# Causal ALiBi attention scaled by an octonion ternary gated feed-forward, plus residual

A Trainium2 kernel in raw Bass, and a series of changes to it. Each change is traced through the code, then its result is given.

The kernel runs three blocks on all engines, ordered by explicit semaphores. The first projects q, k and v into DRAM scratch and runs the gated feed-forward for the first chunks of 512 tokens. The second runs that feed-forward for the last chunk, with the first row maxima beside it, and 16 groups of four heads: SP loads Q, K and V into three slots, PE and DVE find the row maxima through three PSUM banks, PE writes scores into banks 0 to 3, ACT exponentiates them into five `probs` slots, and PE accumulates products in bank 6. `interleave` fixes where PE's maximum tiles fall among scores and products. The third block normalises, projects, multiplies by the gate and adds the residual.

## The inputs

The reference program's inputs, by name, type and shape:

~~~text
L0_attn_x: float32 [2, 1024, 512]
L0_attn_w_qkv: float32 [1536, 512]
L0_attn_b_qkv: float32 [1536]
L0_attn_w_out: float32 [512, 512]
L0_attn_b_out: float32 [512]
L0_ffn_w_gate: float32 [8, 170, 64]
L0_ffn_w_up: float32 [8, 170, 64]
L0_ffn_w_down: float32 [8, 64, 170]
~~~

## The kernel

This version passes the check below. Parts that the changes do not touch are left out, as marked.

~~~python
import concourse.bass as bass
from concourse import mybir
from contextlib import ExitStack
B, S, D, H = 2, 1024, 512, 32
HD = D // H
T = B * S
P = 128
KT = D // P
CH = 512
NCH = T // CH
TT = CH // P
OC = 8
HO, DO = 1366 // OC, D // OC
HID = OC * HO
HT = -(-HID // P)
GRP = HO // 2
EPS = 1e-5
TRIPLES = [(1, 2, 3), (1, 4, 5), (1, 7, 6), (2, 4, 6), (2, 5, 7), (3, 4, 7), (3, 6, 5)]
QH = 4
NQ = H // QH
QUADS = B * NQ
KB = S // P
TERM_Q = [0, 0, 1, 1, 0, 2]
TERM_K = [0, 1, 0, 1, 2, 0]
ROWS_QK = HD * len(TERM_Q)
ROWS_MAX = ROWS_QK + 3
ROWS_ALL = ROWS_MAX + 3
SLOTS = 3
INV_SCALE = 4.0
MASKED = -1.0e9 * INV_SCALE
X_SCALE = 256.0
H_SCALE = 2.0 ** -19
def octonion():
    by = [[None] * OC for _ in range(OC)]
    by[0][0] = (0, 1.0)
    for i in range(1, OC):
        by[i][i] = (0, 1.0)
# ... lines 38 to 44 left out
OCT = octonion()
QK0, V0, GU0, DN0 = 0, 2 * KT, 2 * KT + TT, 2 * KT + TT + 2 * HT
TILES = DN0 + TT
LAST = NCH - 1
LN_AT = [1, 2, 3, 6, 7]
LN_STEPS = 4 + 4 + 1 + 4 + 4
NSIG = 3
# ... lines 52 to 62 left out
MRING = 3
MAXT = max_tiles()
NMAX = len(MAXT)
NITEM = NMAX + 1
ROWS_AT = 2
# ... lines 68 to 73 left out
STEPS = steps()
NST = len(STEPS)
COLS = [sum(w for _, _, w in blocks) for _, blocks in STEPS]
DIAG = [n for n, (c, blocks) in enumerate(STEPS) if blocks[0][0] >= 4 * c]
ENDS = [max(n for n, st in enumerate(STEPS) if st[0] == c) for c in range(S // CH)]
LEAD = 11
LAG = 3
PSLOTS = 5
def position(u, i):
    if isinstance(u, int) and u == 0:
        at = i - (i > ROWS_AT)
        return at, at % MRING
    if isinstance(u, int) and u == QUADS:
        return QUADS * NITEM - 1, (QUADS * NITEM - 1) % MRING
    return u * NITEM - 1 + i, (i - 1) % MRING
def interleave(first, ahead, lead):
    main = []
    for n in range(NST):
        main += [("scores", 0, (n, pair), 2 * COLS[n] + 2 * P * len(STEPS[n][1]) * (n in DIAG)) for pair in range(2)]
        if n >= LAG:
            main.append(("products", 0, n - LAG, 4 * COLS[n - LAG]))
        elif not first:
            main.append(("products", -1, NST + n - LAG, 4 * COLS[NST + n - LAG]))
    items = [(1, i) for i in range(LEAD, NITEM)] if ahead else []
    items += [(2, i) for i in (range(LEAD) if lead else [ROWS_AT])] if ahead else []
    cost = [P if i == ROWS_AT else MAXT[i - (i > ROWS_AT)][2] * MAXT[i - (i > ROWS_AT)][4] + 64 for _, i in items]
    whole, done, out, spent = sum(m[3] for m in main), 0, [], 0
    for m in main:
        out.append(m[:3])
        done += m[3]
        while items and (spent + cost[0] / 2) * whole <= done * (sum(cost) + spent):
            spent += cost.pop(0)
            out.append(("maximum", *items.pop(0)))
    return out + [("maximum", *x) for x in items]
def program(nc, x, w_qkv, b_qkv, w_out, b_out, w_gate, w_up, w_down, alibi, out):
    f32, f32r, bf16, f16 = mybir.dt.float32, mybir.dt.float32r, mybir.dt.bfloat16, mybir.dt.float16
    ALU, ACT, AX = mybir.AluOpType, mybir.ActivationFunctionType, mybir.AxisListType
    q_scr = nc.dram_tensor("q_scr", [B, 3, D, S], bf16, kind="Internal").ap()
    k_scr = nc.dram_tensor("k_scr", [B, 3, D, S], bf16, kind="Internal").ap()
    v_scr = nc.dram_tensor("v_scr", [T, D], f32, kind="Internal").ap()
    g_scr = nc.dram_tensor("g_scr", [T, D], f32, kind="Internal").ap()
    o_scr = nc.dram_tensor("o_scr", [B, 2, NQ, P, CH], f32, kind="Internal").ap()
    r_scr = nc.dram_tensor("r_scr", [B, 2, NQ, QH, CH], f32, kind="Internal").ap()
    xf = x.rearrange("b s d -> (b s) d")
    outf = out.rearrange("b s d -> (b s) d")
    top = ExitStack()
    with top:
        def alloc(stack, name, shape, dt):
            return stack.enter_context(nc.sbuf_tensor(name, shape, dt))
        def sem(name):
            return top.enter_context(nc.semaphore(name))
        psum = top.enter_context(nc.psum_tensor("psum", [P, 8, CH], f32))
# ... lines 126 to 131 left out
        OH = alloc(top, "OH", [P, KT, D], f32r)
        OL = alloc(top, "OL", [P, KT, D], f32r)
        ffn = ExitStack()
        top.enter_context(ffn)
        MG = alloc(ffn, "MG", [P, KT, 2, HID], f16)
        MD = alloc(ffn, "MD", [P, HT, D], f16)
# ... lines 138 to 142 left out
        NG, ND = 2 * 2 * OC * DO, OC * HO
        GN = shared[0:GRP, 0:NG].rearrange("p (w g j d) -> p w g j d", w=2, g=2, j=OC)
        DN = shared[:, NG:NG + ND].rearrange("p (j d) -> p j d", j=OC)
# ... lines 146 to 185 left out
        g_stored = [sem(f"g_stored{i}") for i in range(2)]
        def evacuated(c, p):
            return c * TILES + TILES + p + 1
        def pe_gated(pe, c, bank, free, beside):
            for t in range(HT):
                for w in range(2):
                    p, n = GU0 + 2 * t + w, hidden_rows(t)
                    free(c, p)
                    for kt in range(KT):
                        wt = MG[:, kt, w, t * P:t * P + n]
                        nc.tensor.matmul(bank(p)[0:n], wt, X16H[:, kt, :], start=(kt == 0), stop=False)
                        last = nc.tensor.matmul(bank(p)[0:n], wt, X16L[:, kt, :], start=False, stop=(kt == KT - 1))
                    last.then_inc(tile_done, 1)
                    beside(p)
            for t in range(TT):
                p, tok = DN0 + t, slice(t * P, (t + 1) * P)
                free(c, p)
                for k in range(HT):
                    n = hidden_rows(k)
                    if t == 0:
                        pe.wait_ge(hl_done, c * HT + k + 1)
                    nc.tensor.matmul(bank(p), HHs[0:n, k, tok], MD[0:n, k, :], start=(k == 0), stop=False)
                    last = nc.tensor.matmul(bank(p), HLs[0:n, k, tok], MD[0:n, k, :], start=False, stop=(k == HT - 1))
                last.then_inc(tile_done, 1)
                beside(p)
        def act_gated(act, c, bank, beside):
            def high(t):
                n = hidden_rows(t)
                act.wait_ge(evac_done, evacuated(c, GU0 + 2 * t + 1))
                nc.scalar.activation(HHs[0:n, t, :], hid[t % NSIG][0:n], ACT.Identity).then_inc(hh_done, 1)
            for t in range(HT):
                p, n = GU0 + 2 * t, hidden_rows(t)
                act.wait_ge(tile_done, c * TILES + p + 1)
                if t >= NSIG:
                    act.wait_ge(hl_done, c * HT + t - NSIG + 1)
# ... lines 221 to 225 left out
            for t in range(TT):
                p = DN0 + t
                act.wait_ge(tile_done, c * TILES + p + 1)
                if t >= NSIG:
                    act.wait_ge(evac_done, evacuated(c, p - NSIG))
                nc.scalar.activation(hid[(HT + t) % NSIG][:], bank(p), ACT.Sigmoid, scale=ffn_scale[:, 0:1]).then_inc(sig_done, 1)
                beside(p)
        def dve_gated(dve, c, bank, beside):
            for t in range(HT):
                p, n, h = GU0 + 2 * t, hidden_rows(t), hid[t % NSIG]
                dve.wait_ge(sig_done, c * (HT + TT) + t + 1)
                nc.vector.tensor_tensor(h[0:n], bank(p)[0:n], h[0:n], ALU.mult).then_inc(evac_done, 1)
                beside(p)
                dve.wait_ge(tile_done, c * TILES + p + 2)
                dve.wait_ge(evac_done, evacuated(c, p))
                nc.vector.scalar_tensor_tensor(out=h[0:n], in0=bank(p + 1)[0:n], scalar=H_SCALE, in1=h[0:n],
                                               op0=ALU.mult, op1=ALU.mult).then_inc(evac_done, 1)
                beside(p + 1)
            for t in range(TT):
# ... lines 245 to 249 left out
        def pool_gated(pool, c):
            for t in range(HT):
                n = hidden_rows(t)
                pool.wait_ge(hh_done, c * HT + t + 1)
                nc.gpsimd.tensor_tensor(HLs[0:n, t, :], hid[t % NSIG][0:n], HHs[0:n, t, :], ALU.subtract).then_inc(hl_done, 1)
        def sp_gated(sp, c):
            for t in range(TT):
                sp.wait_ge(evac_done, evacuated(c, DN0 + t))
                sp.dma_start(g_scr[bass.ds(c * CH + t * P, P), :], g_stage[t % 2][:]).then_inc(g_stored[t % 2], 16)
        one = ExitStack()
        with one:
            WH = alloc(one, "WH", [P, KT, 3 * D], f32r)
            WL = alloc(one, "WL", [P, KT, 3 * D], f32r)
            XH = alloc(one, "XH", [P, KT, CH], f32r)
            XL = alloc(one, "XL", [P, KT, CH], f32r)
# ... lines 265 to 267 left out
            NMDN = OC // 2 * ND
# ... lines 269 to 289 left out
            NWT = 4 * KT
            NTT = 4
            RING = 6
# ... lines 293 to 354 left out
            def _(sp):
                def load_weight(og):
                    src = w_qkv[og * D:(og + 1) * D, :] if og < 3 else w_out
                    sp.dma_start(wslot[og % 2], src.rearrange("(t p) d -> p t d", p=P)).then_inc(w_loaded[og % 2], 16)
                def store_qkv(c):
                    for m in range(2 * KT):
                        scr = q_scr if m < KT else k_scr
                        sp.wait_ge(q3_done, c * 2 * KT + m + 1)
                        sp.dma_start(scr[bass.ds(c // 2, 1), :, (m % KT) * P:(m % KT + 1) * P, bass.ds(c % 2 * CH, CH)].rearrange("a r p t -> p (a r) t"),
                                     qk_stage[m % 2][:]).then_inc(qk_stored[m % 2], 16)
                    for t in range(TT):
                        sp.wait_ge(evac_done, evacuated(c, V0 + t))
                        sp.dma_start(v_scr[bass.ds(c * CH + t * P, P), :], v_stage[t % 2][:]).then_inc(v_stored[t % 2], 16)
                def chunk(c):
                    sp.wait_ge(xt_done, c * KT + KT)
                    sp.dma_start(xin[:], xf[bass.ds((c + 1) * CH, CH), :].rearrange("(t p) d -> p t d", p=P)).then_inc(x_loaded, 16)
                    store_qkv(c)
                    sp_gated(sp, c)
                sp.dma_start(xin[:], xf[0:CH, :].rearrange("(t p) d -> p t d", p=P)).then_inc(x_loaded, 16)
                load_weight(0)
                load_weight(1)
                for og in (2, 3):
                    sp.wait_ge(wt_done, (og - 1) * KT)
                    load_weight(og)
                with sp.Fori(0, LAST) as c:
                    chunk(c)
                store_qkv(LAST)
                for i in range(2):
                    sp.wait_ge(qk_stored[i], NCH * KT * 16 + 16)
                    sp.wait_ge(v_stored[i], NCH * TT // 2 * 16 + 16)
            @block.gpsimd
            def _(pool):
                for w, src in enumerate((w_gate, w_up)):
                    for g in range(2):
                        pool.dma_start(GN[:, w, g], src[:, g * GRP:(g + 1) * GRP, :].rearrange("j p d -> p j d")
                                       ).then_inc(ffn_loaded, 16)
                for r in range(2):
                    pool.dma_start(DN[DO * r:DO * (r + 1)], w_down.rearrange("j o d -> o j d")).then_inc(ffn_loaded, 16)
                pool.dma_start(bq_col[:], b_qkv[0:2 * D].rearrange("(t p) -> p t", p=P),
                               allow_slow_non_contiguous=True).then_inc(bias_loaded, 16)
                pool.dma_start(bv_row[:], b_qkv[2 * D:3 * D].partition_broadcast(P)).then_inc(bias_loaded, 16)
                nc.gpsimd.memset(identf[:], 0.0).then_inc(s_const, 1)
                nc.gpsimd.memset(identb[:], 0.0).then_inc(s_const, 1)
                nc.gpsimd.memset(causal[:], 0.0).then_inc(s_const, 1)
                nc.gpsimd.memset(ones[:], 1.0).then_inc(s_const, 1)
                pool.wait_ge(s_const, 4)
                nc.gpsimd.affine_select(out=identf[:], in_=identf[:], compare_op=ALU.not_equal, fill=1.0, base=0,
                                        pattern=[[-1, P]], channel_multiplier=1).then_inc(s_const, 1)
                nc.gpsimd.affine_select(out=identb[:], in_=identb[:], compare_op=ALU.not_equal, fill=1.0, base=0,
                                        pattern=[[-1, P]], channel_multiplier=1).then_inc(s_const, 1)
                nc.gpsimd.affine_select(out=causal[:], in_=causal[:], compare_op=ALU.is_ge, fill=MASKED, base=0,
                                        pattern=[[-1, P]], channel_multiplier=1).then_inc(s_const, 1)
                nc.gpsimd.memset(primer[:, 0:1], 0.0).then_inc(evac_done, TILES)
                for i in range(2):
                    for n, ring in enumerate((qk_stored, v_stored, g_stored)):
                        nc.gpsimd.memset(primer[:, 1 + 3 * i + n:2 + 3 * i + n], 0.0).then_inc(ring[i], 16)
                def third(c):
                    for m in range(2 * KT):
                        pool.wait_ge(q2_done, c * 2 * KT + m + 1)
                        nc.gpsimd.tensor_tensor(qk_stage[m % 2][:, 2, :], rest[m % 2][:], qk_stage[m % 2][:, 1, :],
                                                ALU.subtract).then_inc(q3_done, 1)
                third(0)
                pool.wait_ge(mdn_done, OC * OC)
                pool_gated(pool, 0)
                with pool.Fori(1, LAST) as c:
                    third(c)
                    pool_gated(pool, c)
                third(LAST)
# ... lines 423 to 479 left out
            def _(dve):
# ... lines 481 to 522 left out
                nc.vector.tensor_reduce(asum[0:DO, 2:3], DN[0:DO].rearrange("p j d -> p (j d)"), AX.X, ALU.add,
                                        apply_absolute_value=True).then_inc(asum_done, 2)
                for n in range(NWT):
                    dve.wait_ge(wh_done, n + 1)
# ... lines 527 to 548 left out
                for k in range(OC):
                    for i in range(OC):
                        j, sign = OCT[k][i]
                        rows = slice(DO * (i % 2), DO * (i % 2 + 1))
                        last = nc.vector.tensor_scalar(MG[rows, i // 2, :, k * HO:(k + 1) * HO], TTs[rows, :, j, :], sign, None, ALU.mult)
                    last.then_inc(mg_done, 1)
                dve_gated(dve, 0, bank_of, beside_of(0))
                with dve.Fori(1, LAST) as c:
# ... lines 557 to 560 left out
            def _(pe):
                def free(c, p):
                    pe.wait_ge(evac_done, emptied(c, p))
                def qk(c):
                    pe.wait_ge(xl_done, c * 2 * KT + 2 * KT)
                    for m in range(2 * KT):
                        cols = slice(m * P, (m + 1) * P)
                        free(c, QK0 + m)
                        for kt in range(KT):
                            nc.tensor.matmul(bank_of(QK0 + m), WH[:, kt, cols], XH[:, kt, :], start=(kt == 0), stop=False)
                            nc.tensor.matmul(bank_of(QK0 + m), WH[:, kt, cols], XL[:, kt, :], start=False, stop=False)
                            last = nc.tensor.matmul(bank_of(QK0 + m), WL[:, kt, cols], XH[:, kt, :], start=False, stop=(kt == KT - 1))
                        last.then_inc(tile_done, 1)
                def v(c):
                    for t in range(TT):
                        tok, cols = slice(t * P, (t + 1) * P), slice(2 * D, 3 * D)
                        free(c, V0 + t)
                        for kt in range(KT):
                            nc.tensor.matmul(bank_of(V0 + t), XH[:, kt, tok], WH[:, kt, cols], start=(kt == 0), stop=False)
                            nc.tensor.matmul(bank_of(V0 + t), XH[:, kt, tok], WL[:, kt, cols], start=False, stop=False)
                            last = nc.tensor.matmul(bank_of(V0 + t), XL[:, kt, tok], WH[:, kt, cols], start=False, stop=(kt == KT - 1))
                        last.then_inc(tile_done, 1)
                def beside_of(c):
                    def beside(p):
# ... lines 585 to 594 left out
                for n in range(NWT):
# ... lines 596 to 600 left out
                    for t in range(TT):
                        last = nc.tensor.transpose(banks[2 + n % RING][:, t * P:(t + 1) * P], wslot[og % 2][:, t, kt * P:(kt + 1) * P], identf[:])
                    last.then_inc(wt_done, 1)
                pe.wait_ge(asum_done, 3)
                pe.wait_ge(xl_done, 2 * KT)
                nc.tensor.matmul(banks[0][:, 0:3], ones[:], asum[:], start=True, stop=True).then_inc(mean_ready, 1)
                pe.wait_ge(wl_done, NWT)
                qk(0)
                pe.wait_ge(tern_gu, 2)
                for n in range(NTT):
# ... lines 611 to 614 left out
                    for jj in range(OC // 2):
                        for g in range(2):
                            at = (jj * 2 + g) * (GRP + 1)
                            for r in range(2):
                                last = nc.tensor.transpose(dst[DO * r:DO * (r + 1), at:at + GRP],
                                                           gtern[:, w, g, jq * (OC // 2) + jj, :], identb[0:GRP, 0:GRP])
                    last.then_inc(tt_done, 1)
                v(0)
                mdn = MDn.rearrange("p k i d -> p k (i d)")
                later = beside_of(0)
                def transpose_down(m):
# ... lines 626 to 628 left out
                    for k in range(OC // 2):
                        last = nc.tensor.transpose(dst[0:hidden_rows(m), k * P:(k + 1) * P],
                                                   mdn[:, k, m * P:m * P + hidden_rows(m)], identb[:])
                    last.then_inc(mdt_done, 1)
                def beside(p):
                    if GU0 <= p < DN0:
# ... lines 635 to 651 left out
        two = ExitStack()
        with two:
            Qs = [alloc(two, f"Qs{i}", [P, QH, S], bf16) for i in range(SLOTS)]
            Ks = [alloc(two, f"Ks{i}", [P, QH, S], bf16) for i in range(SLOTS)]
            Vs = [alloc(two, f"Vs{i}", [P, KB, 2 * QH * HD], f32) for i in range(SLOTS)]
            probs = [alloc(two, f"probs{i}", [P, QH, CH], f32) for i in range(PSLOTS - 1)]
            probs.append(X16[:].rearrange("p a k t -> p (a k t)").bitcast(f32).rearrange("p (h t) -> p h t", h=QH))
            mx = [alloc(two, f"mx{i}", [P, QH, KB], f32) for i in range(2)]
            mx2 = [alloc(two, f"mx2{i}", [P, QH, KB // 2], f32) for i in range(2)]
            mrest = alloc(two, "mrest", [P, QH * KB], f32)
            mparts = alloc(two, "mparts", [P, 3, QH * KB], bf16)
            mrows = alloc(two, "mrows", [3 * QH * KB, P], bf16)
            osum = [alloc(two, f"osum{i}", [P, CH], f32) for i in range(2)]
            stack_ones = sem("stack_ones")
            v_ones = sem("v_ones")
            stacked = [sem(f"stacked{i}") for i in range(SLOTS)]
            max_filled = sem("max_filled")
            max_read = sem("max_read")
            max_step = sem("max_step")
            m_stacked = sem("m_stacked")
            s_filled = sem("s_filled")
            exp_done = sem("exp_done")
            pv_done = sem("pv_done")
            o_copied = sem("o_copied")
            o_stored = [sem(f"o_stored{i}") for i in range(2)]
            NLOAD = 2 * len(TERM_Q) + 2
            MSTEP = 5
            s_bank = [psum[:, 0:2, :], psum[:, 2:4, :]]
            m_bank = [banks[4], banks[5], banks[7]]
            pv_bank = banks[6]
            gated_banks = [banks[i] for i in (0, 1, 2, 3, 6)]
            FRING = len(gated_banks)
            early = [(0, i) for i in range(NITEM) if i != ROWS_AT] + [(1, i) for i in range(LEAD)]
            EARLY_FROM, EARLY_GU, EARLY_DN = 6, 2, 5
            def gated_bank(p):
                return gated_banks[(p - GU0) % FRING]
            def early_beside(p):
                def before(p):
                    gu = min(max(p - GU0 - EARLY_FROM, 0), 2 * HT - EARLY_FROM)
                    return gu * EARLY_GU + max(p - DN0, 0) * EARLY_DN
                return early[before(p):] if p == TILES - 1 else early[before(p):before(p + 1)]
            def stack_uses(t, s):
                return ((t - s) // SLOTS + 1) * NLOAD * 16
            block = two.enter_context(nc.Block())
            @block.sync
            def _(sp):
                def load(t, s, free):
                    if free:
                        sp.wait_ge(s_filled, (t - SLOTS) * (2 * NST) + 2 * NST)
                    b, hq = t // NQ, t % NQ
                    for n, (qp, kp) in enumerate(zip(TERM_Q, TERM_K)):
                        rows = slice(n * HD, (n + 1) * HD)
                        for dst, scr, part in ((Qs, q_scr, qp), (Ks, k_scr, kp)):
                            sp.dma_start(dst[s][rows], scr[bass.ds(b, 1), part, bass.ds(hq * (QH * HD), QH * HD)].rearrange("a (h d) t -> d (a h) t", d=HD)
                                         ).then_inc(stacked[s], 16)
                    if not free:
                        sp.wait_ge(stack_ones, 2 * SLOTS)
                    sp.dma_start(Ks[s][ROWS_QK:ROWS_MAX], alibi[bass.ds(hq * QH, QH)].rearrange("h r t -> r h t")).then_inc(stacked[s], 16)
                    if free:
                        sp.wait_ge(pv_done, (t - SLOTS) * NST + NST + PSLOTS)
                    sp.dma_start(Vs[s][:, :, 0:QH * HD], v_scr[bass.ds(b * S, S), bass.ds(hq * (QH * HD), QH * HD)].rearrange("(k p) c -> p k c", p=P)
                                 ).then_inc(stacked[s], 16)
                def maximum(t, s):
                    sp.wait_ge(max_read, position(t + 1, ROWS_AT)[0] + 1 + MRING)
                    sp.dma_start(Qs[s][ROWS_MAX:ROWS_ALL], mrows[:]).then_inc(m_stacked, 16)
                def store(t, c):
                    sp.wait_ge(o_copied, t * 2 + c + 1)
                    sp.dma_start(o_scr[bass.ds(t // NQ, 1), c, bass.ds(t % NQ, 1)].rearrange("a b p t -> p (a b) t"), osum[c][:]
                                 ).then_inc(o_stored[c], 16)
                def step(t, s, ahead, lead):
                    if lead:
                        load(t + 2, (s + 2) % SLOTS, True)
                    store(t - 1, 1)
                    store(t, 0)
                    if ahead:
                        maximum(t + 1, (s + 1) % SLOTS)
                load(0, 0, False)
                load(1, 1, False)
                sp_gated(sp, LAST)
                load(2, 2, False)
                maximum(0, 0)
                store(0, 0)
                maximum(1, 1)
                with sp.Fori(0, 4) as g:
                    for s in range(SLOTS):
                        step(g * SLOTS + s + 1, (s + 1) % SLOTS, True, True)
                step(13, 1, True, True)
                step(14, 2, True, False)
                step(15, 0, False, False)
                store(15, 1)
                for c in range(2):
                    sp.wait_ge(o_stored[c], QUADS * 16 + 16)
                    sp.wait_ge(g_stored[c], NCH * TT // 2 * 16 + 16)
            @block.gpsimd
            def _(pool):
                for n, (ring, count) in enumerate(((exp_done, 2), (max_read, MRING), (pv_done, PSLOTS), (m_stacked, 16),
                                                   (o_stored[0], 16), (o_stored[1], 16))):
                    nc.gpsimd.memset(primer[:, n:n + 1], 0.0).then_inc(ring, count)
                for i in range(SLOTS):
                    nc.gpsimd.memset(Vs[i][:, :, QH * HD:], 1.0).then_inc(v_ones, 1)
                pool_gated(pool, LAST)
            @block.scalar
            def _(act):
                def step(t, first):
                    for n in range(NST):
                        for pair in range(2):
                            act.wait_ge(s_filled, t * (2 * NST) + 2 * n + pair + 1)
                            act.wait_ge(pv_done, t * NST + n + 1)
                            nc.scalar.activation(probs[n % PSLOTS][:, 2 * pair:2 * pair + 2, 0:COLS[n]], s_bank[pair][:, :, 0:COLS[n]],
                                                 ACT.Exp, scale=1.0 / INV_SCALE).then_inc(exp_done, 1)
                        if n == LAG - 1 and not first:
                            copy_out(t - 1, 1, ENDS[1])
                        if n == ENDS[0] + LAG:
                            copy_out(t, 0, ENDS[0])
                def copy_out(t, c, n):
                    act.wait_ge(pv_done, t * NST + n + 1 + PSLOTS)
                    act.wait_ge(o_stored[c], t * 16 + 16)
                    nc.scalar.activation(osum[c][:], pv_bank, ACT.Copy).then_inc(o_copied, 1)
                act_gated(act, LAST, gated_bank, lambda p: None)
                step(0, True)
                with act.Fori(0, 5) as g:
                    for i in range(3):
                        step(g * 3 + i + 1, False)
                copy_out(QUADS - 1, 1, ENDS[1])
            @block.vector
            def _(dve):
                def read_max(t, i, s):
                    at, bank = position(t, i)
                    dve.wait_ge(max_filled, at + 1)
                    if i == ROWS_AT:
                        dve.wait_ge(m_stacked, t * 16)
                        nc.vector.tensor_copy(mrows[:], m_bank[bank][0:3 * QH * KB, 0:P // 2].bitcast(bf16)).then_inc(max_read, 1)
                        return
                    qb, h, n, k0, keys = MAXT[i - (i > ROWS_AT)]
                    dst = mx[s][:, h:h + n, qb:qb + 1] if k0 == 0 else mx2[s][:, h:h + n, qb - 4:qb - 3]
                    nc.vector.tensor_reduce(dst, m_bank[bank][:, 0:n * keys].rearrange("p (n k) -> p n k", n=n), AX.X, ALU.max
                                            ).then_inc(max_read, 1)
                def parts(t, s):
                    dve.wait_ge(max_read, position(t, NITEM - 1)[0] + 1 + MRING)
                    nc.vector.tensor_tensor(mx[s][:, :, 4:8], mx[s][:, :, 4:8], mx2[s][:], ALU.max).then_inc(max_step, 1)
# ... lines 792 to 797 left out
                    dve.wait_ge(max_step, t * MSTEP + 3)
                    nc.vector.tensor_copy(mparts[:, 1, :], mrest[:]).then_inc(max_step, 1)
                    dve.wait_ge(max_step, t * MSTEP + 4)
                    nc.vector.tensor_tensor(mparts[:, 2, :], mrest[:], mparts[:, 1, :], ALU.subtract).then_inc(max_step, 1)
                def beside(p):
                    for t, i in early_beside(p):
                        read_max(t, i, t)
                        if (t, i) == (0, NITEM - 1):
                            parts(0, 0)
                for i in range(SLOTS):
                    nc.vector.memset(Qs[i][ROWS_QK:P], 1.0).then_inc(stack_ones, 1)
                    nc.vector.memset(Ks[i][ROWS_QK:P], 1.0).then_inc(stack_ones, 1)
                dve_gated(dve, LAST, gated_bank, beside)
                for i in range(LEAD, NITEM):
                    read_max(1, i, 1)
                parts(1, 1)
                with dve.Fori(1, QUADS // 2) as g:
                    for s in range(2):
                        for i in range(NITEM):
                            read_max(g * 2 + s, i, s)
                        parts(g * 2 + s, s)
                read_max(QUADS, ROWS_AT, 0)
            @block.tensor
            def _(pe):
                def fill_max(t, i, s):
                    at, bank = position(t, i)
                    if i == 0:
                        if isinstance(t, int) and t == 0:
                            pe.wait_ge(stack_ones, 2 * SLOTS)
                        pe.wait_ge(stacked[s], stack_uses(t, s))
                    pe.wait_ge(max_read, at + 1)
                    if i == ROWS_AT:
                        pe.wait_ge(max_step, t * MSTEP)
                        nc.tensor.transpose(m_bank[bank][0:3 * QH * KB, 0:P // 2].bitcast(bf16), mparts[:].rearrange("p r n -> p (r n)"), identb[:]
                                            ).then_inc(max_filled, 1)
                        return
                    qb, h, n, k0, keys = MAXT[i - (i > ROWS_AT)]
                    masked = k0 + keys == (qb + 1) * P
                    for hh in range(n):
                        dst = m_bank[bank][:, hh * keys:(hh + 1) * keys]
                        last = nc.tensor.matmul(dst, Qs[s][0:ROWS_MAX, h + hh, qb * P:(qb + 1) * P], Ks[s][0:ROWS_MAX, h + hh, k0:k0 + keys],
                                                start=True, stop=not masked)
                        if masked:
                            last = nc.tensor.matmul(dst[:, keys - P:keys], identb[:], causal[:], start=False, stop=True)
                    last.then_inc(max_filled, 1)
                def scores(t, n, pair, s):
                    c, blocks = STEPS[n]
                    pe.wait_ge(exp_done, t * (2 * NST) + 2 * n + pair + 1)
                    for h in range(2):
                        for kb, at, cols in blocks:
                            scored = nc.tensor.matmul(s_bank[pair][:, h, at:at + cols], Ks[s][0:ROWS_ALL, 2 * pair + h, kb * P:(kb + 1) * P],
                                                    Qs[s][0:ROWS_ALL, 2 * pair + h, (c + 1) * CH - cols:(c + 1) * CH], start=True, stop=n not in DIAG)
                            last = nc.tensor.matmul(s_bank[pair][:, h, at:at + P], causal[:], identb[:], start=False, stop=True) if n in DIAG else scored
                    last.then_inc(s_filled, 1)
                def products(t, n, s):
                    c, blocks = STEPS[n]
                    pe.wait_ge(exp_done, t * (2 * NST) + 2 * n + 2 + 2)
                    if blocks[0][0] == 0 and not (isinstance(t, int) and t == 0 and c == 0):
                        pe.wait_ge(o_copied, t * 2 + c)
                    for kb, at, cols in blocks:
                        for h in range(QH):
                            last = nc.tensor.matmul(pv_bank[32 * h:32 * h + 32, CH - cols:CH], Vs[s][:, kb, h::QH],
                                                    probs[n % PSLOTS][:, h, at:at + cols], start=(kb == 0), stop=(kb == 4 * c + 3))
                    last.then_inc(pv_done, 1)
                def step(t, s, ahead, lead):
                    pe.wait_ge(m_stacked, t * 16 + 32)
                    for kind, a, b in interleave(isinstance(t, int) and t == 0, ahead, lead):
                        if kind == "scores":
                            scores(t, *b, s)
                        elif kind == "products":
                            products(t + a, b, (s + a) % SLOTS)
                        else:
                            fill_max(t + a, b, (s + a) % SLOTS)
                def free(c, p):
                    if p - GU0 >= FRING:
                        pe.wait_ge(evac_done, evacuated(c, p - FRING))
                def beside(p):
                    for t, i in early_beside(p):
                        fill_max(t, i, t)
                pe_gated(pe, LAST, gated_bank, free, beside)
                pe.wait_ge(v_ones, SLOTS)
                step(0, 0, True, True)
                with pe.Fori(0, 4) as g:
                    for s in range(SLOTS):
                        step(g * SLOTS + s + 1, (s + 1) % SLOTS, True, True)
                step(13, 1, True, True)
                step(14, 2, True, False)
                step(15, 0, False, False)
                for n in range(NST - LAG, NST):
                    products(15, n, 0)
        ffn.close()
        three = ExitStack()
        with three:
# ... lines 891 to 894 left out
            AH = [alloc(three, f"AH{i}", [P, KT, CH], f32r) for i in range(2)]
            AL = [alloc(three, f"AL{i}", [P, KT, CH], f32r) for i in range(2)]
# ... lines 897 to 914 left out
            TOK_LOADS, SUM_LOADS = 2, 4 * KT
            block = three.enter_context(nc.Block())
            @block.sync
            def _(sp):
                sp.dma_start(den[:], o_scr.rearrange("b c q (h x d) t -> x d (b c q) h t", x=2, d=HD)[1, 0]).then_inc(den_loaded, 16)
                sp.dma_start(bo_row[:], b_out.partition_broadcast(P)).then_inc(bo_loaded, 16)
                sp.wait_ge(den_done, 1)
                sp.dma_start(r_scr.rearrange("b c q h t -> (b c q h) t"), den[:]).then_inc(rec_stored, 16)
                sp.wait_ge(rec_stored, 16)
                with sp.Fori(0, NCH // 2) as g:
                    for i in range(2):
                        sp.wait_ge(al_done, g * (2 * KT) + i * KT + KT)
                        for kt in range(KT):
                            for u in range(2):
                                rows = slice(QH * HD * u, QH * HD * (u + 1))
                                src = o_scr[bass.ds(g, 1), i, 2 * kt + u].rearrange("a (h x d) t -> x (a h) d t", x=2, d=HD)
                                sp.dma_start(num[i][rows, kt], src[0]).then_inc(sums_loaded[i], 16)
                                src = r_scr[bass.ds(g, 1), i, 2 * kt + u].rearrange("a h t -> (a h) t").unsqueeze(1)
                                sp.dma_start(rec[i][rows, kt], src.to_broadcast([QH, HD, CH])).then_inc(sums_loaded[i], 16)
                        sp.wait_ge(fin_done, g * (2 * TT) + i * TT + TT)
                        for dst, src in ((gate, g_scr), (xres, xf)):
                            sp.dma_start(dst[i][:], src[bass.ds(g * (2 * CH) + i * CH, CH), :].rearrange("(t p) d -> p t d", p=P)
                                         ).then_inc(tok_loaded[i], 16)
            @block.gpsimd
            def _(pool):
                for n, (ring, count) in enumerate(((al_done, 2 * KT), (fin_done, 2 * TT), (proj_read, 2 * TT), (proj_done, 2 * TT))):
                    nc.gpsimd.memset(primer[:, n:n + 1], 0.0).then_inc(ring, count)
                with pool.Fori(0, NCH // 2) as g:
                    for i in range(2):
                        for t in range(TT):
                            n = g * (2 * TT) + i * TT + t
                            pool.wait_ge(gated_done, n + 1)
                            nc.gpsimd.tensor_tensor(fin[:, bass.ds(n, 1), :].rearrange("p a d -> p (a d)"), scaled[t % 2][:], xres[i][:, t, :], ALU.add).then_inc(fin_done, 1)
                            pool.wait_ge(fin_done, n + 1 + 2 * TT)
                            pool.dma_start(outf[bass.ds(g * (2 * CH) + i * CH + t * P, P), :], fin[:, bass.ds(n, 1), :].rearrange("p a d -> p (a d)")).then_inc(fin_stored, 16)
                pool.wait_ge(fin_stored, NCH * TT * 16)
            @block.vector
            def _(dve):
                def prepare(c):
                    i = c % 2
                    dve.wait_ge(sums_loaded[i], (c // 2 + 1) * SUM_LOADS * 16)
                    for kt in range(KT):
                        nc.vector.tensor_tensor(num[i][:, kt, :], num[i][:, kt, :], rec[i][:, kt, :], ALU.mult).then_inc(att_done, 1)
                    for kt in range(KT):
                        dve.wait_ge(ah_done, c * KT + kt + 1)
                        nc.vector.tensor_tensor(AL[i][:, kt, :], num[i][:, kt, :], AH[i][:, kt, :].bitcast(f32), ALU.subtract).then_inc(al_done, 1)
                def finish(c):
                    i = c % 2
                    dve.wait_ge(tok_loaded[i], (c // 2 + 1) * TOK_LOADS * 16)
                    for t in range(TT):
                        n = c * TT + t
                        dve.wait_ge(proj_done, n + 1 + 2 * TT)
                        if n >= 2:
                            dve.wait_ge(fin_done, n - 1 + 2 * TT)
                        nc.vector.tensor_tensor(scaled[t % 2][:], banks[TT * i + t], bo_row[:], ALU.add).then_inc(proj_read, 1)
                        dve.wait_ge(proj_read, n + 1 + 2 * TT)
                        nc.vector.tensor_tensor(scaled[t % 2][:], scaled[t % 2][:], gate[i][:, t, :], ALU.mult).then_inc(gated_done, 1)
                dve.wait_ge(den_loaded, 16)
                nc.vector.reciprocal(den[:], den[:]).then_inc(den_done, 1)
                dve.wait_ge(bo_loaded, 16)
                prepare(0)
                for c in range(1, NCH):
                    prepare(c)
                    finish(c - 1)
                finish(NCH - 1)
            @block.scalar
            def _(act):
                with act.Fori(0, NCH // 2) as g:
                    for i in range(2):
                        act.wait_ge(proj_done, g * (2 * TT) + i * TT + TT)
                        for kt in range(KT):
                            act.wait_ge(att_done, g * (2 * KT) + i * KT + kt + 1)
                            nc.scalar.activation(AH[i][:, kt, :], num[i][:, kt, :], ACT.Copy).then_inc(ah_done, 1)
            @block.tensor
            def _(pe):
                with pe.Fori(0, NCH // 2) as g:
                    for i in range(2):
                        pe.wait_ge(al_done, g * (2 * KT) + i * KT + KT + 2 * KT)
                        for t in range(TT):
                            tok = slice(t * P, (t + 1) * P)
                            pe.wait_ge(proj_read, g * (2 * TT) + i * TT + t + 1)
                            for kt in range(KT):
                                nc.tensor.matmul(banks[TT * i + t], AH[i][:, kt, tok], OH[:, kt, :], start=(kt == 0), stop=False)
                                nc.tensor.matmul(banks[TT * i + t], AH[i][:, kt, tok], OL[:, kt, :], start=False, stop=False)
                                last = nc.tensor.matmul(banks[TT * i + t], AL[i][:, kt, tok], OH[:, kt, :], start=False, stop=(kt == KT - 1))
                            last.then_inc(proj_done, 1)
def alibi_parts():
    import numpy as np
    m = np.arange(1, H + 1, dtype=np.float32) * np.float32(8 / H)
    slopes = np.float32(1.0) / np.power(np.float32(2.0), m)
    rest = slopes[:, None] * np.arange(1 - S, 1, dtype=np.float32)[None, :] * np.float32(INV_SCALE)
    parts = []
    for _ in range(3):
        bits = rest.view(np.uint32) & np.uint32(0xFFFF0000)
        parts.append((bits >> 16).astype(np.uint16))
        rest = rest - bits.view(np.float32)
    return np.ascontiguousarray(np.stack(parts, axis=1))
_INS = ["L0_attn_x", "L0_attn_w_qkv", "L0_attn_b_qkv", "L0_attn_w_out", "L0_attn_b_out", "L0_ffn_w_gate", "L0_ffn_w_up", "L0_ffn_w_down"]
def kernel(**inputs):
    import numpy as np
    import concourse.bacc as bacc
    from concourse.bass_utils import run_bass_kernel_spmd
    nc = bacc.Bacc("TRN2", target_bir_lowering=False, num_devices=1)
    arrays = {f"in_{name}": np.ascontiguousarray(inputs[name]) for name in _INS}
    args = [nc.dram_tensor(n, a.shape, mybir.dt.from_np(a.dtype), kind="ExternalInput").ap() for n, a in arrays.items()]
    arrays["alibi"] = alibi_parts()
    alibi = nc.dram_tensor("alibi", arrays["alibi"].shape, mybir.dt.uint16, kind="ExternalInput").ap().bitcast(mybir.dt.bfloat16)
    out = nc.dram_tensor("out", (B, S, D), mybir.dt.float32, kind="ExternalOutput").ap()
    program(nc, *args, alibi, out)
    r = run_bass_kernel_spmd(nc, [arrays], core_ids=[0])
    return r.results[0]["out"]
~~~

## The check

Each version is built for the chip and then run in the instruction-level simulator with its race detector on. The run must end, and the outputs must be finite and agree with the reference within bounds. A version can fail by a data race (a PSUM bank conflict among them), a semaphore race, a deadlock, NaN or inf, wrong values, a read of memory that it has not written, or a refusal by the build. The simulator fills memory that was never written with NaN and refuses most reads of bytes that still belong to an earlier tile.

## Change 1, to the kernel above

~~~diff
--- before.py
+++ after.py
@@ -662,7 +662,7 @@
             mparts = alloc(two, "mparts", [P, 3, QH * KB], bf16)
             mrows = alloc(two, "mrows", [3 * QH * KB, P], bf16)
             osum = [alloc(two, f"osum{i}", [P, CH], f32) for i in range(2)]
-            stack_ones = sem("stack_ones")
+            q_ones = sem("q_ones")
             v_ones = sem("v_ones")
             stacked = [sem(f"stacked{i}") for i in range(SLOTS)]
             max_filled = sem("max_filled")
@@ -682,7 +682,7 @@
             gated_banks = [banks[i] for i in (0, 1, 2, 3, 6)]
             FRING = len(gated_banks)
             early = [(0, i) for i in range(NITEM) if i != ROWS_AT] + [(1, i) for i in range(LEAD)]
-            EARLY_FROM, EARLY_GU, EARLY_DN = 6, 2, 5
+            EARLY_FROM, EARLY_GU, EARLY_DN = 6, 3, 5
             def gated_bank(p):
                 return gated_banks[(p - GU0) % FRING]
             def early_beside(p):
@@ -704,9 +704,7 @@
                         for dst, scr, part in ((Qs, q_scr, qp), (Ks, k_scr, kp)):
                             sp.dma_start(dst[s][rows], scr[bass.ds(b, 1), part, bass.ds(hq * (QH * HD), QH * HD)].rearrange("a (h d) t -> d (a h) t", d=HD)
                                          ).then_inc(stacked[s], 16)
-                    if not free:
-                        sp.wait_ge(stack_ones, 2 * SLOTS)
-                    sp.dma_start(Ks[s][ROWS_QK:ROWS_MAX], alibi[bass.ds(hq * QH, QH)].rearrange("h r t -> r h t")).then_inc(stacked[s], 16)
+                    sp.dma_start(Ks[s][ROWS_QK:ROWS_ALL], alibi[bass.ds(hq * QH, QH)].rearrange("h r t -> r h t")).then_inc(stacked[s], 16)
                     if free:
                         sp.wait_ge(pv_done, (t - SLOTS) * NST + NST + PSLOTS)
                     sp.dma_start(Vs[s][:, :, 0:QH * HD], v_scr[bass.ds(b * S, S), bass.ds(hq * (QH * HD), QH * HD)].rearrange("(k p) c -> p k c", p=P)
@@ -725,11 +723,12 @@
                     store(t, 0)
                     if ahead:
                         maximum(t + 1, (s + 1) % SLOTS)
-                load(0, 0, False)
-                load(1, 1, False)
+                for i in range(SLOTS):
+                    sp.dma_start(Qs[i][ROWS_QK:ROWS_MAX], alibi[0:QH, ROWS_MAX - ROWS_QK:].rearrange("h r t -> r h t")).then_inc(q_ones, 16)
+                for i in range(SLOTS):
+                    load(i, i, False)
+                maximum(0, 0)
                 sp_gated(sp, LAST)
-                load(2, 2, False)
-                maximum(0, 0)
                 store(0, 0)
                 maximum(1, 1)
                 with sp.Fori(0, 4) as g:
@@ -804,9 +803,6 @@
                         read_max(t, i, t)
                         if (t, i) == (0, NITEM - 1):
                             parts(0, 0)
-                for i in range(SLOTS):
-                    nc.vector.memset(Qs[i][ROWS_QK:P], 1.0).then_inc(stack_ones, 1)
-                    nc.vector.memset(Ks[i][ROWS_QK:P], 1.0).then_inc(stack_ones, 1)
                 dve_gated(dve, LAST, gated_bank, beside)
                 for i in range(LEAD, NITEM):
                     read_max(1, i, 1)
@@ -823,7 +819,7 @@
                     at, bank = position(t, i)
                     if i == 0:
                         if isinstance(t, int) and t == 0:
-                            pe.wait_ge(stack_ones, 2 * SLOTS)
+                            pe.wait_ge(q_ones, SLOTS * 16)
                         pe.wait_ge(stacked[s], stack_uses(t, s))
                     pe.wait_ge(max_read, at + 1)
                     if i == ROWS_AT:
@@ -875,6 +871,7 @@
                     for t, i in early_beside(p):
                         fill_max(t, i, t)
                 pe_gated(pe, LAST, gated_bank, free, beside)
+                pe.wait_ge(evac_done, evacuated(LAST, TILES - 1))
                 pe.wait_ge(v_ones, SLOTS)
                 step(0, 0, True, True)
                 with pe.Fori(0, 4) as g:
@@ -1008,6 +1005,7 @@
         bits = rest.view(np.uint32) & np.uint32(0xFFFF0000)
         parts.append((bits >> 16).astype(np.uint16))
         rest = rest - bits.view(np.float32)
+    parts += [np.full((H, S), 0x3F80, np.uint16)] * 3
     return np.ascontiguousarray(np.stack(parts, axis=1))
 _INS = ["L0_attn_x", "L0_attn_w_qkv", "L0_attn_b_qkv", "L0_attn_w_out", "L0_attn_b_out", "L0_ffn_w_gate", "L0_ffn_w_up", "L0_ffn_w_down"]
 def kernel(**inputs):
~~~

The ones rows of Qs and Ks now come by DMA from an extended alibi instead of DVE memsets, EARLY_GU becomes 3, maximum(0, 0) precedes sp_gated, and PE gains an evac_done wait. Two things are to be checked: whether max_read reaches maximum(0, 0)'s count without DVE needing a g_stored from sp_gated(sp, LAST), and whether each Qs and Ks row read is written under a semaphore PE waits on.

`maximum(0, 0)` waits for `max_read` at position(1, 2) + 1 + 3 = 44. Three are primed, so 41 reads are needed. Eight query blocks in 512-column banks make 38 tiles, NITEM is 39, and read 41 is item (1, 2). With EARLY_GU at 3, tiles 18 to 33 hand out three items each, and read 41 falls beside tile 31. The down tiles, whose `g_stage` sp_gated stores, begin at DN0 = 34. The fills need DMAs that SP issues before this wait and DVE's own `parts(0, 0)`, so the count arrives.

The 14 DMAs of a load bring `stacked[s]` to 224, which is `stack_uses`. They write rows 0:96 of Qs and Ks, and Ks rows 96:102, the last three as 0x3F80, bf16 1.0. Qs rows 96:99 come under `q_ones`, 3 × 16 = 48, awaited before the first fill. Rows 99:102 of Qs come from `maximum` under `m_stacked`. No matmul reads Qs or Ks past their first 102 rows.

PE's new wait for evacuated(3, 37) = 190 = 38 primed + 4 × 38 keeps scores off banks 0 to 3 until the last gated tile is evacuated.

Verdict: it passes the check.

Result: the version passed the check.

## Change 2, to the kernel above

~~~diff
--- before.py
+++ after.py
@@ -89,7 +89,7 @@
 def interleave(first, ahead, lead):
     main = []
     for n in range(NST):
-        main += [("scores", 0, (n, pair), 2 * COLS[n] + 2 * P * len(STEPS[n][1]) * (n in DIAG)) for pair in range(2)]
+        main += [("scores", 0, (n, pair), 2 * COLS[n]) for pair in range(2)]
         if n >= LAG:
             main.append(("products", 0, n - LAG, 4 * COLS[n - LAG]))
         elif not first:
~~~

The change drops the diagonal-mask term from the scores cost in interleave, which shifts where fill_max items fall among scores and products on PE. Two things are to be checked: whether products(-1, NST - 1) stays ahead of item (2, 0), whose stacked wait needs a load gated by pv_done, and whether every maximum item is still issued once, in the order in which read_max consumes m_bank.

Item (2, 0) of step t waits on `stacked` from load(t + 2), whose V load waits for `pv_done` of all products of t - 1. `products(-1, NST - 1)` is the ninth main entry, at n = 2. The causal blocks sum to 1280 + 3328 = 4608 columns, so a later step's main list now costs 8 × 4608 = 36864. Up to the ninth entry it costs at most 3 × 4096 = 12288, one third.

The item list is one full set: 18432 columns, 38 × 64 and 128, together 20992. The 11 items from (2, 0) on cost at most 11 × 576 = 6336, so at least 14656, or 69%, is spent before (2, 0). The `while` test admits it only when `done` passes that share, well after the ninth entry. In step 0 the load is `load(2, 2, False)`, with no `pv_done` wait.

The list is built before any cost is compared and only popped from the front, with the remainder appended by `return`. Costs move places, never order or number. DVE's `read_max` follows the same sequence, and each fill waits for `max_read` at its own position, so `m_bank` reuse stays ordered.

Verdict: it passes the check.

Result: the version passed the check.

## Change 3, to the kernel above

This one passes the check and is taken as given; a later change starts from it.

~~~diff
--- before.py
+++ after.py
@@ -664,6 +664,7 @@
             osum = [alloc(two, f"osum{i}", [P, CH], f32) for i in range(2)]
             stack_ones = sem("stack_ones")
             v_ones = sem("v_ones")
+            coarse_loaded = sem("coarse_loaded")
             stacked = [sem(f"stacked{i}") for i in range(SLOTS)]
             max_filled = sem("max_filled")
             max_read = sem("max_read")
@@ -671,6 +672,7 @@
             m_stacked = sem("m_stacked")
             s_filled = sem("s_filled")
             exp_done = sem("exp_done")
+            masked_done = sem("masked_done")
             pv_done = sem("pv_done")
             o_copied = sem("o_copied")
             o_stored = [sem(f"o_stored{i}") for i in range(2)]
~~~

## Change 4, on top of change 3

~~~diff
--- before.py
+++ after.py
@@ -25,6 +25,8 @@
 ROWS_QK = HD * len(TERM_Q)
 ROWS_MAX = ROWS_QK + 3
 ROWS_ALL = ROWS_MAX + 3
+SUB = 32
+ROWS_COARSE = ROWS_ALL + S // P * (P // SUB - 1)
 SLOTS = 3
 INV_SCALE = 4.0
 MASKED = -1.0e9 * INV_SCALE
@@ -89,7 +91,7 @@
 def interleave(first, ahead, lead):
     main = []
     for n in range(NST):
-        main += [("scores", 0, (n, pair), 2 * COLS[n] + 2 * P * len(STEPS[n][1]) * (n in DIAG)) for pair in range(2)]
+        main += [("scores", 0, (n, pair), 2 * COLS[n]) for pair in range(2)]
         if n >= LAG:
             main.append(("products", 0, n - LAG, 4 * COLS[n - LAG]))
         elif not first:
@@ -105,7 +107,7 @@
             spent += cost.pop(0)
             out.append(("maximum", *items.pop(0)))
     return out + [("maximum", *x) for x in items]
-def program(nc, x, w_qkv, b_qkv, w_out, b_out, w_gate, w_up, w_down, alibi, out):
+def program(nc, x, w_qkv, b_qkv, w_out, b_out, w_gate, w_up, w_down, alibi, coarse, out):
     f32, f32r, bf16, f16 = mybir.dt.float32, mybir.dt.float32r, mybir.dt.bfloat16, mybir.dt.float16
     ALU, ACT, AX = mybir.AluOpType, mybir.ActivationFunctionType, mybir.AxisListType
     q_scr = nc.dram_tensor("q_scr", [B, 3, D, S], bf16, kind="Internal").ap()
@@ -658,6 +660,7 @@
             probs.append(X16[:].rearrange("p a k t -> p (a k t)").bitcast(f32).rearrange("p (h t) -> p h t", h=QH))
             mx = [alloc(two, f"mx{i}", [P, QH, KB], f32) for i in range(2)]
             mx2 = [alloc(two, f"mx2{i}", [P, QH, KB // 2], f32) for i in range(2)]
+            idle = alloc(two, "idle", [P, 1], f32)
             mrest = alloc(two, "mrest", [P, QH * KB], f32)
             mparts = alloc(two, "mparts", [P, 3, QH * KB], bf16)
             mrows = alloc(two, "mrows", [3 * QH * KB, P], bf16)
@@ -729,6 +732,10 @@
                         maximum(t + 1, (s + 1) % SLOTS)
                 load(0, 0, False)
                 load(1, 1, False)
+                for i in range(SLOTS):
+                    for n, dst in enumerate((Qs, Ks)):
+                        sp.dma_start(dst[i][ROWS_ALL:ROWS_COARSE], coarse[n].unsqueeze(1).to_broadcast([ROWS_COARSE - ROWS_ALL, QH, S])
+                                     ).then_inc(coarse_loaded, 16)
                 sp_gated(sp, LAST)
                 load(2, 2, False)
                 maximum(0, 0)
@@ -752,6 +759,15 @@
                 for i in range(SLOTS):
                     nc.gpsimd.memset(Vs[i][:, :, QH * HD:], 1.0).then_inc(v_ones, 1)
                 pool_gated(pool, LAST)
+                with pool.Fori(0, QUADS) as t:
+                    for m, n in enumerate(DIAG):
+                        pool.wait_ge(exp_done, t * (2 * NST) + 2 * n + 2 + 2)
+                        nc.gpsimd.tensor_tensor(idle[:], primer[:, 0:1], primer[:, 0:1], ALU.add)
+                        for _, at, _ in STEPS[n][1]:
+                            square = probs[n % PSLOTS][:, :, at:at + P]
+                            last = nc.gpsimd.affine_select(out=square, in_=square, compare_op=ALU.is_ge, fill=0.0, base=0,
+                                                           channel_multiplier=-1, pattern=[[0, QH], [1, P]])
+                        last.then_inc(masked_done, 1)
             @block.scalar
             def _(act):
                 def step(t, first):
@@ -847,13 +863,16 @@
                     pe.wait_ge(exp_done, t * (2 * NST) + 2 * n + pair + 1)
                     for h in range(2):
                         for kb, at, cols in blocks:
-                            scored = nc.tensor.matmul(s_bank[pair][:, h, at:at + cols], Ks[s][0:ROWS_ALL, 2 * pair + h, kb * P:(kb + 1) * P],
-                                                    Qs[s][0:ROWS_ALL, 2 * pair + h, (c + 1) * CH - cols:(c + 1) * CH], start=True, stop=n not in DIAG)
-                            last = nc.tensor.matmul(s_bank[pair][:, h, at:at + P], causal[:], identb[:], start=False, stop=True) if n in DIAG else scored
+                            last = nc.tensor.matmul(s_bank[pair][:, h, at:at + cols], Ks[s][0:ROWS_COARSE, 2 * pair + h, kb * P:(kb + 1) * P],
+                                                    Qs[s][0:ROWS_COARSE, 2 * pair + h, (c + 1) * CH - cols:(c + 1) * CH], start=True, stop=n not in DIAG)
+                            if n in DIAG: last = nc.tensor.matmul(s_bank[pair][:, h, at:at + P], causal[:], identb[:], start=False, stop=True)
                     last.then_inc(s_filled, 1)
                 def products(t, n, s):
                     c, blocks = STEPS[n]
-                    pe.wait_ge(exp_done, t * (2 * NST) + 2 * n + 2 + 2)
+                    if n in DIAG:
+                        pe.wait_ge(masked_done, t * len(DIAG) + DIAG.index(n) + 1)
+                    else:
+                        pe.wait_ge(exp_done, t * (2 * NST) + 2 * n + 2 + 2)
                     if blocks[0][0] == 0 and not (isinstance(t, int) and t == 0 and c == 0):
                         pe.wait_ge(o_copied, t * 2 + c)
                     for kb, at, cols in blocks:
@@ -878,6 +897,7 @@
                         fill_max(t, i, t)
                 pe_gated(pe, LAST, gated_bank, free, beside)
                 pe.wait_ge(v_ones, SLOTS)
+                pe.wait_ge(coarse_loaded, 2 * SLOTS * 16)
                 step(0, 0, True, True)
                 with pe.Fori(0, 4) as g:
                     for s in range(SLOTS):
@@ -1011,6 +1031,15 @@
         parts.append((bits >> 16).astype(np.uint16))
         rest = rest - bits.view(np.float32)
     return np.ascontiguousarray(np.stack(parts, axis=1))
+def coarse_mask():
+    import numpy as np
+    rows = np.zeros((2, ROWS_COARSE - ROWS_ALL, S), np.float32)
+    per = P // SUB - 1
+    for n in range(S // P * per):
+        block, border = n // per * P, n // per * P + (n % per + 1) * SUB
+        rows[0, n, border - SUB:border] = 1.0
+        rows[1, n, border:block + P] = MASKED
+    return (rows.view(np.uint32) >> 16).astype(np.uint16)
 _INS = ["L0_attn_x", "L0_attn_w_qkv", "L0_attn_b_qkv", "L0_attn_w_out", "L0_attn_b_out", "L0_ffn_w_gate", "L0_ffn_w_up", "L0_ffn_w_down"]
 def kernel(**inputs):
     import numpy as np
@@ -1021,7 +1050,9 @@
     args = [nc.dram_tensor(n, a.shape, mybir.dt.from_np(a.dtype), kind="ExternalInput").ap() for n, a in arrays.items()]
     arrays["alibi"] = alibi_parts()
     alibi = nc.dram_tensor("alibi", arrays["alibi"].shape, mybir.dt.uint16, kind="ExternalInput").ap().bitcast(mybir.dt.bfloat16)
+    arrays["coarse"] = coarse_mask()
+    coarse = nc.dram_tensor("coarse", arrays["coarse"].shape, mybir.dt.uint16, kind="ExternalInput").ap().bitcast(mybir.dt.bfloat16)
     out = nc.dram_tensor("out", (B, S, D), mybir.dt.float32, kind="ExternalOutput").ap()
-    program(nc, *args, alibi, out)
+    program(nc, *args, alibi, coarse, out)
     r = run_bass_kernel_spmd(nc, [arrays], core_ids=[0])
     return r.results[0]["out"]
~~~

The change adds coarse mask rows to Qs and Ks and a Pool affine_select on the diagonal squares of probs, keeps the causal matmul, and drops its term from interleave's cost. Two things are to be checked: whether masked_done orders both exp writes and every affine_select of a slot before products reads it, and whether the coarse rows land after the stack_ones memsets and before scores reads them.

Pool waits for `exp_done` at t * (2 * NST) + 2 * n + 4, which is two primed increments plus both Exps of step n. It then runs each `affine_select`, and the last one adds 1 to `masked_done`. `products` waits for that step's count, and each Q7 core takes Pool instructions in order, so the slot is masked before it is read.

`load(0, 0, False)` waits for `stack_ones` at 6, all memsets of rows 96:128. SP issues the coarse DMAs into rows 102:126 after it, and PE waits for 6 × 16 = 96 on `coarse_loaded` before step 0. Both places hold.

The break is `nc.gpsimd.tensor_tensor(idle[:], ...)`. It carries no `then_inc`, and every DIAG step writes `idle` again. Steps 0 and 1 are both in DIAG. Before the second write Pool waits only for `exp_done` at 6; ACT's Exps of step 1 need primed `pv_done` counts and scores that PE issues before `products(0)`, so no wait leads back to the first write. Two writes of one buffer stand unordered. On a chip each core rewrites its own 16 partitions in order, per the Trainium skill's GPSIMD page, and nothing reads `idle`; only the detector's rule is broken.

Verdict: it fails with a data race.

Result: the version failed with a data race.

~~~text
RaceCondition: Single-core race (core 0)
WRITE(idle) without proper synchronization with prior op WRITE(idle) which is Pool instruction #113, but this WRITE is only synchronized with Pool instructions through #112.
Prior Instruction I-3510 :  PL TensorTensor wait:S[exp_done]>=R[Pool_tmp_3507] out=[dt.float32@idle_set:[[1, 128], [1, 1]]] in=[dt.float32@primer_set:[[16, 128], [1, 1]], dt.float32@primer_set:[[16, 128], [1, 1]]] op=AluOpType.add 
Current Instruction I-3515 :  PL TensorTensor wait:S[exp_done]>=R[Pool_tmp_3512] out=[dt.float32@idle_set:[[1, 128], [1, 1]]] in=[dt.float32@primer_set:[[16, 128], [1, 1]], dt.float32@primer_set:[[16, 128], [1, 1]]] op=AluOpType.add 
~~~

## Change 5, on top of change 1

~~~diff
--- before.py
+++ after.py
@@ -871,7 +871,6 @@
                     for t, i in early_beside(p):
                         fill_max(t, i, t)
                 pe_gated(pe, LAST, gated_bank, free, beside)
-                pe.wait_ge(evac_done, evacuated(LAST, TILES - 1))
                 pe.wait_ge(v_ones, SLOTS)
                 step(0, 0, True, True)
                 with pe.Fori(0, 4) as g:
~~~

The change removes PE's wait on evac_done for the last gated tile, which stood between pe_gated and step(0, 0, True, True). Two things are to be checked: whether the remaining waits order DVE's and ACT's last reads of banks 0 to 3 before scores writes s_bank, and whether they order the last gated read of bank 6 before products writes pv_bank.

`gated_bank` puts down tiles 34 to 37 in banks 2, 3, 6 and 0, and ACT reads each with `ACT.Sigmoid`. Scores of pair 1 write banks 2 and 3. PE's `free` reaches only evacuated(3, 32), and `hl_done` covers the gate and up tiles. With NITEM at 39 (38 tiles in 512-column banks), the last early fill needs 46 reads, and `m_stacked` at 32 needs 41, since `maximum(0, 0)` stands before sp_gated. Between the two pairs `interleave` admits at most items (1, 11) and (1, 12), needing 48. DVE makes all 48 beside tiles up to 33. `exp_done` at 2 is primed.

So no wait of PE follows the Sigmoid of tile 34. The first scores matmul of pair 1 writes bank 2 while that read can be running, and the Trainium skill's PSUM page calls two engines on one bank and quadrant a hardware error.

Tiles 35 and 37 in banks 3 and 0 are equally open, but their Sigmoids come later on ACT's FIFO queue. For bank 6, `products` waits for `exp_done` at 4, and those Exps run behind every Sigmoid on that queue, so ACT's read there is ordered.

Verdict: it fails with a data race.

Result: the version failed with a data race.

~~~text
PsumBankConflict: PSUM bank conflict (core 0): PE WRITE(psum) and the earlier Activation READ(psum) both use PSUM bank 2, partitions 0-31, and nothing orders them: the earlier instruction is Activation instruction #264 and engine PE is only synchronized with Activation instructions through #263. Two engines may not access one 2048-byte PSUM bank within the same 32-partition quadrant at the same time, reads included and whether or not their bytes overlap (here partitions 0-127 on Activation and 0-127 on PE): the bank is one single-ported RAM per partition and the hardware does not arbitrate. On trn2 the NEFF runs to completion and NRT reports TRAINIUM_NC_ERROR_TYPE_PSUM_COLLISION (NRT_EXEC_COMPLETED_WITH_ERR, code 1004), a colliding read can return corrupted data and a colliding Activation or DVE write is mostly dropped; measured for every pairing of a PE write, an Activation read or write and a DVE read or write in one block, clean across quadrants and across banks. Order the two with a semaphore wait, or put them on different banks. (neuron-cc's scheduler fences such pairs, in a pass concourse does not run; Tile serializes the accesses to each PSUM bank.)
[cut]
~~~
